# A change to a kernel

A Trainium2 kernel in raw Bass. Each change is traced through the code before it is run; then its result is given, and at the end why.

## The inputs

From the reference program:

~~~python
kernel_name = 'mk_adj_preln_d1_adj_r2_e80e70'
~~~

The reference program's inputs, by name, type and shape:

~~~text
x: float32 [2048, 256]
adj: int32 [2048, 2048]
nodemask: int32 [2048]
L0_gnn_h_target: float32 [2048, 256]
L0_gnn_ln1_scale: float32 [256]
L0_gnn_ln1_bias: float32 [256]
L0_gnn_Wq: float32 [256, 256]
L0_gnn_bq: float32 [256]
L0_gnn_Wk: float32 [256, 256]
L0_gnn_bk: float32 [256]
L0_gnn_Wv: float32 [256, 256]
L0_gnn_bv: float32 [256]
L0_gnn_Wo: float32 [256, 256]
L0_gnn_bo: float32 [256]
L0_gnn_ln2_scale: float32 [256]
L0_gnn_ln2_bias: float32 [256]
L0_gnn_W1: float32 [256, 1024]
L0_gnn_W2: float32 [1024, 256]
~~~

## The kernel

This version passes the check below. Parts that the changes do not touch are left out, as marked.

~~~python
from contextlib import ExitStack
import concourse.bass as bass
from concourse import mybir
ALU = mybir.AluOpType
ACT = mybir.ActivationFunctionType
AX = mybir.AxisListType
F32 = mybir.dt.float32
F32R = mybir.dt.float32r
I32 = mybir.dt.int32
P = 128
N = 2048
D = 256
H = 8
HD = D // H
F = 4 * D
EPS = 1e-5
NEG = 1e30
HUGE = 3e38
QSCALE = -float(HD) ** -0.5
NB = N // P
DC = D // P
FC = F // P
GT = 512
GB = GT // P
NG = N // GT
HG = P // HD
PAIR = 2 * P
NPAIR = N // PAIR
CH = 1024
# ... lines 30 to 37 left out
RING = 3
# ... lines 39 to 44 left out
PR = 4
MR = 16
CR = HG
FR = 4
POOL_LOW = (1, 3)
VECTOR_LOW = tuple(f for f in range(FC) if f not in POOL_LOW)
def program(nc, x, adj, nodemask, h_target, ln1_scale, ln1_bias, Wq, bq, Wk, bk, Wv, bv, Wo, bo,
            ln2_scale, ln2_bias, W1, W2, out):
    with ExitStack() as ctx:
        def sb(name, shape, dt=F32):
            return ctx.enter_context(nc.sbuf_tensor(name, shape, dt))
        def sem(name):
            return ctx.enter_context(nc.semaphore(name))
        parts_scr = nc.dram_tensor("parts_scr", (2, D, N), F32).ap()
        bias_scr = nc.dram_tensor("bias_scr", (D,), F32).ap()
        ctx_scr = nc.dram_tensor("ctx_scr", (D, N), F32).ap()
        ht_scr = nc.dram_tensor("ht_scr", (N, D), F32).ap()
        kst = sb("kst", [P, H, N], F32R)
        qst = sb("qst", [P, 2, H, PAIR], F32R)
        vals = sb("vals", [P, NB, D])
        prob = sb("prob", [P, PR, N])
        probT = sb("probT", [P, 2, NB, PAIR])
        mask = sb("mask", [P, 2, 2, N])
        cpart = sb("cpart", [P, CR, PAIR])
        csum = sb("csum", [P, 2, PAIR])
        cin0 = sb("cin0", [P, DC, GT])
        ident = sb("ident", [P, P])
        part_sel = sb("part_sel", [P, HD])
        head_sel_r = sb("head_sel_r", [H, D], F32R)
        minhalf = sb("minhalf", [P, MR])
        minrow = sb("minrow", [P, MR // 2])
        denrow = sb("denrow", [P, 2, 2, H])
        rden = sb("rden", [P, NB, H])
# ... lines 78 to 85 stand in the diff
        stats = sb("stats", [P, GB, 6])
        mv = sb("mv", [P, 2, GB, 2])
        vareps = sb("vareps", [P, 2, GB])
# ... lines 89 to 95 stand in the diff
        ofs = D + 3 * DC * D
# ... lines 97 to 109 stand in the diff
        ofs = 12 * GB
# ... lines 111 to 119 stand in the diff
        gelh, gell = (k1[:, s * FC * GT:(s + 1) * FC * GT].rearrange("p (c n) -> p c n", c=FC)
                      for s in range(2))
        ofs = 2 * FC * GT
        w12l = k1[:, ofs:ofs + 2 * FC * D].rearrange("p (w n) -> p w n", w=2)
        ofs += 2 * FC * D
        hidTh, hidTl = (k1[:, ofs + s * DC * GT:ofs + (s + 1) * DC * GT].rearrange("p (c n) -> p c n", c=DC)
# ... lines 126 to 128 left out
        ofs += 2 * DC * GT
        rdT = k1[0:H, ofs:ofs + 4 * GT].rearrange("p (g s n) -> p g s n", g=2, s=2)
# ... lines 131 to 143 left out
        score = [ctx.enter_context(nc.psum_tensor(f"score{i}", [P, CH], F32)) for i in range(2)]
        trA = ctx.enter_context(nc.psum_tensor("trA", [P, GT], F32))
        trB = ctx.enter_context(nc.psum_tensor("trB", [P, GT], F32))
        pv = ctx.enter_context(nc.psum_tensor("pv", [P, GT], F32))
        trC = ctx.enter_context(nc.psum_tensor("trC", [P, GT], F32))
        ring = (trA, trB, trC)
        bank = [score[0][:, 0:GT], score[0][:, GT:CH], score[1][:, 0:GT], score[1][:, GT:CH],
                trA[:, :], trB[:, :], pv[:, :], trC[:, :]]
        s_rows = sem("mask_and_biases_loaded")
        s_w1 = sem("ln1_loaded")
        s_wq = sem("query_weights_loaded")
        s_wk = sem("key_weights_loaded")
        s_wv = sem("value_weights_loaded")
# ... lines 157 to 164 stand in the diff
        s_adj0 = sem("adj_loaded0")
        s_adj1 = sem("adj_loaded1")
        s_psel = sem("part_selector_ready")
        s_biases = sem("biases_copied")
        s_zero = sem("constants_zeroed")
        s_const = sem("constants_ready")
        s_stat = sem("stats_taken")
        s_mv1 = sem("moments_x")
# ... lines 173 to 175 left out
        s_relu = sem("relu_done")
        s_xn = sem("normalised")
        s_sc = sem("scaled")
        s_tp = sem("rows_transposed")
        s_tc = sem("transposes_shifted")
        s_prj = sem("projected")
        s_vp = sem("values_projected")
        s_hi = sem("high_part")
# ... lines 184 to 192 stand in the diff
        s_bst = sem("output_bias_stored")
        s_qst = [sem(f"queries_stacked{b}") for b in range(2)]
        s_hts = sem("targets_stored")
        s_htin = sem("targets_loaded")
        s_m0 = sem("first_mask_ready")
# ... lines 198 to 204 left out
        s_evD = sem("copied_by_vector")
# ... lines 206 to 223 left out
        s_hsel = sem("head_selector_ready")
# ... lines 225 to 247 left out
        def rows(a, g):
            return a.rearrange("(b p) d -> p b d", p=P)[:, g * GB:(g + 1) * GB, :]
        def wait(eng, s, value):
            if isinstance(value, int) and value <= 0:
                return
            eng.wait_ge(s, value)
# ... lines 254 to 268 left out
        def wait_emptied(eng, i, at):
            first = isinstance(i, int) and i == 0
            before = at - RING
# ... lines 272 to 277 left out
            wait(eng, s, n if first else (i - 1) * IN_BODY[who] + n)
        block = ctx.enter_context(nc.Block())
        STEPS = [("t", 0)] + [("s", g) for g in range(NG)] + [("t", g) for g in range(1, NG)]
        SOURCES = [k for k, (kind, _) in enumerate(STEPS) if kind == "s"]
        LAST_SOURCE = SOURCES[-1]
        def is_source(k):
            return STEPS[k][0] == "s"
        def sources_until(k):
            return sum(1 for j in SOURCES if j <= k)
        def targets_until(k):
            return k + 1 - sources_until(k)
        def tokens(k):
            return xs[k // NG][:, k % NG * GB:(k % NG + 1) * GB, :]
        def turned(k):
            return turned_ring[:, k % 2, :, :]
        def slice_of(k, c):
            return ((sources_until(k) if is_source(k) else targets_until(k)) - 1) * DC + c
        def split_halves(k, c):
# ... lines 296 to 302 stand in the diff
                mask[:, b, :, :].bitcast(I32),
                adj[bass.ds(pair * PAIR, PAIR), :].rearrange("(b p) n -> p b n", p=P)).then_inc(s, 16)
        def load_queries(sp, pair, b):
            for quad in range(4):
                sp.dma_start(
                    qst[HD * quad:HD * (quad + 1), b, :, :].bitcast(F32),
                    parts_scr[QUADRANTS[quad], :, bass.ds(pair * PAIR, PAIR)].rearrange(
                        "(h d) n -> d h n", d=HD)).then_inc(s_qst[b], 16)
        @block.sync
        def _(sp):
            def load_rows(k):
                kind, g = STEPS[k]
# ... lines 315 to 332 stand in the diff
            for r, b in enumerate((bo, ln1_bias)):
                sp.dma_start(brow[:, r, :], b.rearrange("(a d) -> a d", a=1)).then_inc(s_wb, 16)
# ... lines 335 to 362 stand in the diff
                p, c = v // DC, v % DC
                pair = i * PAIRS_IN_BODY + p
                sp.wait_ge(s_sumc, i * (BU // HG) + v + 1)
                sp.nop(nofuse=True)
                sp.dma_start(ctx_scr[c * P:(c + 1) * P, bass.ds(pair * PAIR, PAIR)],
                             csum[:, v % 2, :]).then_inc(s_cst[v % 2], 16)
            def refill(i, p):
# ... lines 370 to 372 left out
                load_adj(sp, pair + 2, (s_adj0, s_adj1)[p])
# ... lines 374 to 399 left out
            sp.wait_ge(s_bst, 16)
            for dst, v in ((s2_bc, ln2_scale), (b2_bc, ln2_bias), (bo_bc, bias_scr)):
                sp.dma_start(dst, v.rearrange("(a d) -> a d", a=1).to_broadcast([P, D])).then_inc(s_w3, 16)
            sp.wait_ge(s_trA, len(SCALAR_FULLS) * NPAIR * H)
            sp.dma_start(htin, rows(ht_scr, 0)).then_inc(s_htin, 16)
            sp.wait_ge(s_pv, NPAIR * H)
# ... lines 406 to 411 left out
            for g in range(NG):
                if g >= 1:
                    sp.wait_ge(s_out, 16 * g)
                sp.dma_start(xres, rows(x, g)).then_inc(s_xr, 16)
                if g + 1 < NG:
                    sp.wait_ge(s_h2, GB * (g + 1))
                    sp.dma_start(htin, rows(ht_scr, g + 1)).then_inc(s_htin, 16)
                if g + 1 < NG:
                    sp.wait_ge(s_y2, GB * (g + 1))
                    sp.dma_start(rows(out, g), xres).then_inc(s_out, 16)
            for j in range(GB):
                sp.wait_ge(s_y2, GB * (NG - 1) + j + 1)
                sp.dma_start(rows(out, NG - 1)[:, j, :], xres[:, j, :]).then_inc(s_out, 16)
            sp.wait_ge(s_out, 16 * (NG - 1 + GB))
        @block.gpsimd
        def _(pool):
            pool.memset(ident[:], 0.0).then_inc(s_zero, 1)
            pool.memset(head_sel, 0.0).then_inc(s_zero, 1)
            pool.memset(half_neg[:], -0.5).then_inc(s_const, 1)
# ... lines 431 to 437 stand in the diff
                               in_=head_sel.rearrange("h (g d) -> h g d", d=HD),
                               compare_op=ALU.not_equal, fill=1.0, base=0,
                               pattern=[[-1, H], [0, HD]], channel_multiplier=1).then_inc(s_const, 1)
            pool.wait_ge(s_const, 1)
            PIECES = 16
# ... lines 443 to 447 left out
            def root(k):
                g = STEPS[k][1]
                pool.wait_ge(s_mv2, GB * (k + 1))
                if is_source(k):
                    pool.wait_ge(s_mv1, GB * sources_until(k))
                    small(pool.tensor_scalar(eps_x[:, k, :], mv_x[:, k, :, 1], EPS, EPS, ALU.add, ALU.mult))
                    small(pool.tensor_tensor(var_h[:, k, :], mv_h[:, k, :, 1], eps_x[:, k, :], ALU.add))
                else:
                    small(pool.tensor_scalar(var_h[:, k, :], mv_h[:, k, :, 1], EPS, None, ALU.add))
                small(pool.tensor_tensor(root_h[:, k, :], var_h[:, k, :], half_neg[:], ALU.pow))
                if k == 0:
                    pool.wait_ge(s_rowsT, 2)
                small(pool.tensor_tensor(rstd_h[:, k, :], root_h[:, k, :], nmaskf[:, g * GB:(g + 1) * GB], ALU.mult))
                small(pool.tensor_tensor(mean_r[:, k, :], mv_h[:, k, :, 0], rstd_h[:, k, :], ALU.mult))
                pool.tensor_scalar(nbias_h[:, k, :], mean_r[:, k, :], -1.0, None, ALU.mult).then_inc(s_r2, 1)
# ... lines 463 to 470 stand in the diff
                w = 2 * N // PIECES
                a = mask[:, b, :, :].rearrange("p a n -> p (a n)")[:, k * w:(k + 1) * w]
                pool.wait_ge(s, count)
                pool.nop(nofuse=True)
# ... lines 475 to 480 stand in the diff
                    p, j = t // (PCH // 2), t % (PCH // 2)
                    pp = (p - 1) % 2
                    fresh = not (last and p == 1)
                    pool.wait_ge(s_mx, i * BCH + 2 * t + 2)
                    if t >= MR // 2 or not (isinstance(i, int) and i == 0):
# ... lines 486 to 511 left out
            def add_x(g):
                for j in range(GB):
                    pool.wait_ge(s_y1, GB * g + j + 1)
                    pool.wait_ge(s_xr, 16 * (g + 1))
                    pool.tensor_tensor(xres[:, j, :], xres[:, j, :], ht2[:, g % 2 * GB + j, :], ALU.add).then_inc(s_y2, 1)
# ... lines 517 to 527 left out
            low_weights(1, s_w2s)
            for g in range(NG):
                gelu_low(g)
                if g + 1 < NG:
                    norm3(g + 1)
# ... lines 533 to 544 stand in the diff
                    t = tokens(k)[:, j, :]
                    act.activation(t, t, ACT.Identity, bias=nbias_h[:, k, j:j + 1],
                                   scale=rstd_h[:, k, j:j + 1]).then_inc(s_xn, 1)
            def high(k, c):
# ... lines 549 to 586 stand in the diff
                if t % (ROWS * H) == 0:
                    wait(act, s_den, i * PAIRS_IN_BODY + p - 1)
                a = prob[:, (t + PR // 2) % PR, :]
                act.activation(a, a, ACT.Exp, bias=minrow[:, t % (MR // 2):t % (MR // 2) + 1], scale=-1.0,
# ... lines 591 to 596 stand in the diff
                if at == 0:
                    wait(act, s_pv, i * BU + u - 1)
                wait(act, s_trA, (i * BU + u) * len(SCALAR_FULLS) + at + 1)
                c, b = j // 4, j % 4 * 4
                act.activation(
                    probT[:, u % 2, b:b + 4, c * P:(c + 1) * P],
                    ring[ring_index(u, j) % RING][:].rearrange("p (s t) -> p s t", t=P), ACT.Copy).then_inc(s_evA, 1)
            def copy_context(i, u):
                wait(act, s_pv, i * BU + u + 1)
                if u % HG == 0:
                    wait(act, s_sum, i * (BU // HG) + u // HG)
                act.activation(cpart[:, u % CR, :], pv[:, 0:PAIR], ACT.Copy).then_inc(s_ctx, 1)
# ... lines 609 to 630 left out
            def copy_rden(g):
                act.wait_ge(s_rt, g + 1)
                b = g if g < 2 else 4 + g
                act.activation(rdT[:, g % 2, 0, :], bank[b][0:H, :], ACT.Copy).then_inc(s_rtc, 1)
# ... lines 635 to 644 left out
            def mask3(g):
                for j in range(GB):
# ... lines 647 to 649 left out
                    act.activation(ht2[:, g % 2 * GB + j, :], hid[:, j, :], ACT.Copy,
                                   scale=nmaskf[:, g * GB + j:g * GB + j + 1]).then_inc(s_n3, 1)
            def copy3(g):
                for c in range(DC):
# ... lines 654 to 657 left out
                    act.activation(hidTh[:, c, :], bank[2 + c], ACT.Copy).then_inc(s_c3, 1)
            def gelu(g):
                for f in range(FC):
# ... lines 661 to 663 left out
                    for dst in (gel[:, f, :], gelh[:, f, :]):
                        act.activation(dst, bank[4 + f % 2], ACT.Gelu_apprx_tanh).then_inc(s_g, 1)
# ... lines 666 to 675 left out
        def _(dve):
            count = [0]
            def moments(k, src_stats, dst, s_dst):
                for j in range(GB):
                    dve.bn_stats(src_stats[:, j, :], tokens(k)[:, j, :]).then_inc(s_stat, 1)
                count[0] += GB
                dve.wait_ge(s_stat, count[0])
                for j in range(GB):
                    dve.bn_aggr(dst[:, k, j, :], src_stats[:, j, :]).then_inc(s_dst, 1)
            def moments_x(k):
                n = sources_until(k)
                dve.wait_ge(s_xin[k], 16)
# ... lines 688 to 770 stand in the diff
                if at == 0:
                    wait(dve, s_pv, i * BU + u - 1)
                wait(dve, s_trD, (i * BU + u) * len(VECTOR_FULLS) + at + 1)
                c, b = j // 4, j % 4 * 4
# ... lines 775 to 777 left out
            def masked_min(i, n):
                t, half = n // 2, n % 2
                p, c = n // PCH, (n % UCH) // 2
                if n % PCH == 0:
                    if isinstance(i, int) and i == 0 and n == 0:
                        dve.wait_ge(s_m0, 1)
                    else:
                        dve.wait_ge(s_m, 16 * (i * PAIRS_IN_BODY + n // PCH))
                if isinstance(i, int) and i == 0 and n == PR:
                    dve.wait_ge(s_hts, 16 * NG)
                    dve.wait_ge(s_tp, DC * len(STEPS))
                dve.wait_ge(s_qk, i * BCH + n + 1)
                dve.nop(nofuse=True)
                dve.tensor_tensor_reduce(
                    out=prob[:, (t + PR // 2) % PR, half * CH:(half + 1) * CH], in0=score[n % 2][:],
                    in1=mask[:, p % 2, c, half * CH:(half + 1) * CH], scale=1.0, scalar=HUGE,
                    op0=ALU.add, op1=ALU.min, accum_out=minhalf[:, n % MR:n % MR + 1]).then_inc(s_mx, 1)
            def copy_sum(i, v):
                wait(dve, s_sum, i * (BU // HG) + v + 1)
                wait(dve, s_cst[v % 2], 16 * (i * (BU // HG // 2) + v // 2))
                dve.tensor_copy(csum[:, v % 2, :], ring[sum_index(v) % RING][:, 0:PAIR]).then_inc(s_sumc, 1)
            def denominators(i, p):
                pair = i * PAIRS_IN_BODY + p
                wait(dve, s_exp, (pair + 1) * ROWS * H)
# ... lines 802 to 832 left out
            def normalise(g):
                dve.wait_ge(s_cin[g], 16)
                for c in range(DC):
                    dve.wait_ge(s_rb, DC * g + c + 1)
                    dve.tensor_tensor(cins[g][:, c, :], bank[2 + c], cins[g][:, c, :],
                                      ALU.mult).then_inc(s_cn, 1)
            def middle(g):
# ... lines 840 to 875 left out
                for j in range(GB):
                    dve.wait_ge(s_n1, GB * g + j + 1)
                    dve.scalar_tensor_tensor(hid[:, j, :], hid[:, j, :], rstd[:, b, j:j + 1], b2_bc,
                                             ALU.mult, ALU.add).then_inc(s_n2, 1)
            def back(g, j):
                if g >= 0:
                    dve.wait_ge(s_f2, GB * g + j + 1)
                    r = ht2[:, g % 2 * GB + j, :]
                    dve.tensor_tensor(r, bank[6 + j % 2][:, 0:D], r, ALU.add).then_inc(s_y1, 1)
# ... lines 885 to 906 left out
            for g in range(NG):
# ... lines 908 to 912 left out
                if g + 2 < NG:
                    normalise(g + 2)
                for j in range(GB - 1):
                    back(g, j)
                if g + 1 < NG:
                    hidden_low(g + 1)
                back(g, GB - 1)
# ... lines 920 to 935 stand in the diff
            def project(k, m):
                w = wqkv[:, 1 if is_source(k) else 0, :, :]
                if k == 0:
# ... lines 939 to 948 stand in the diff
                n = sources_until(k) - 1
                if n == 0:
                    pe.wait_ge(s_wv, 16)
                wait(pe, s_ve, 2 * (n - 1) + half + 1)
                for j in (2 * half, 2 * half + 1):
                    for c in range(DC):
                        mm = pe.matmul(bank[4 + half][:, j % 2 * D:(j % 2 + 1) * D],
# ... lines 956 to 998 stand in the diff
                for k in range(CH // GT):
                    at = half * CH + k * GT
                    mm = pe.matmul(score[n % 2][:, k * GT:(k + 1) * GT],
                                   qst[:, p % 2, h, c * P:(c + 1) * P], kst[:, h, at:at + GT],
                                   start=True, stop=True)
                mm.then_inc(s_qk, 1)
# ... lines 1005 to 1010 stand in the diff
                wait_emptied(pe, i, at if isinstance(i, int) and i == 0 else ring_index(u + BU, j))
                dst = ring[at % RING]
                for b in range(4):
                    col = (j % 4 * 4 + b) * P
                    mm = pe.transpose(dst[:, b * P:(b + 1) * P], prob[:, (t + PR // 2) % PR, col:col + P], ident[:])
                mm.then_inc(mine, 1)
            def context(i, u):
                h = u % H
                wait(pe, s_evD, (i * BU + u + 1) * len(VECTOR_FULLS))
                wait(pe, s_evA, (i * BU + u + 1) * len(SCALAR_FULLS))
                wait(pe, s_ctx, i * BU + u)
                for k in range(NB // HG):
                    for j in range(HG):
                        sblk = HG * k + j
                        mm = pe.matmul(pv[HD * j:HD * (j + 1), 0:PAIR], vals[:, sblk, h * HD:(h + 1) * HD],
                                       probT[:, u % 2, sblk, :], start=(k == 0), stop=(k == NB // HG - 1))
                mm.then_inc(s_pv, 1)
            def sum_parts(i, v):
                wait(pe, s_ctx, i * BU + HG * (v + 1))
                at = sum_index(v)
                if isinstance(i, int) and i == TRIPS:
                    wait(pe, s_sumc, i * (BU // HG) + v)
                else:
                    wait_emptied(pe, i, at if isinstance(i, int) else sum_index(v + BU // HG))
                for j in range(HG):
                    mm = pe.matmul(ring[at % RING][HD * j:HD * (j + 1), 0:PAIR], part_sel[:], cpart[:, j, :],
                                   start=True, stop=True)
                mm.then_inc(s_sum, 1)
            def step(i, w, first, over):
                def due(lag):
                    return not (first and w < lag) and not (over and w >= lag)
                if due(0):
                    if w % H == 0:
                        pe.wait_ge(s_qst[w // H], 64 * (i + 1))
# ... lines 1045 to 1061 left out
                if due(1):
                    turn_probs(i, w - 1, 6)
                if due(0):
                    scores(i, UCH * w + 3)
                if due(1):
# ... lines 1067 to 1076 stand in the diff
                for w in range(BU):
                    step(i, w, False, False)
            def turn_rden(g):
                b = g if g < 2 else 4 + g
                for j in range(GB):
                    mm = pe.transpose(bank[b][0:H, j * P:(j + 1) * P], rden[:, g * GB + j, :], ident[:])
                mm.then_inc(s_rt, 1)
            def spread(g):
# ... lines 1085 to 1088 left out
                for c in range(DC):
                    for part in range(2):
                        mm = pe.matmul(bank[2 + c], head_sel_r[:, c * P:(c + 1) * P], rdT[:, g % 2, part, :],
                                       start=(part == 0), stop=(part == 1))
                    mm.then_inc(s_rb, 1)
            def project_out(g):
# ... lines 1095 to 1100 left out
                for j in range(GB):
                    for c in range(DC):
                        mm = pe.matmul(bank[j // 2][:, D * (j % 2):D * (j % 2) + D],
                                       cins[g][:, c, j * P:(j + 1) * P], wo[:, c, :],
                                       start=(c == 0), stop=(c == DC - 1))
                    mm.then_inc(s_wo, 1)
            for w in range(SUM_LAG + 1):
                step(TRIPS, w, False, True)
                if w == STEP_TURN:
                    pe.wait_ge(s_mx, NPAIR * PCH)
                    pe.wait_ge(s_hsel, 1)
# ... lines 1112 to 1121 left out
            def turn3(g):
                for c in range(DC):
                    for j in range(GB):
# ... lines 1125 to 1128 left out
                        mm = pe.transpose(bank[2 + c][:, j * P:(j + 1) * P],
# ... lines 1130 to 1136 left out
            def ffn1(g):
# ... lines 1138 to 1140 left out
                for f in range(FC):
                    if g * FC + f >= 2:
                        pe.wait_ge(s_g, 2 * (g * FC + f - 1))
                    for c in range(DC):
                        at = slice(f * P, (f + 1) * P)
                        mm = split_products(bank[4 + f % 2], (w1h[:, c, at], w1l[:, c, at]),
                                            (hidTh[:, c, :], hidTl[:, c, :]), c == 0, c == DC - 1)
                    mm.then_inc(s_f1, 1)
            def ffn2(g, js):
# ... lines 1150 to 1153 left out
                for j in js:
                    if GB * g + j >= 2:
                        pe.wait_ge(s_y1, GB * g + j - 1)
                    for f in range(FC):
# ... lines 1158 to 1162 left out
                        at = slice(j * P, (j + 1) * P)
                        mm = split_products(bank[6 + j % 2][:, 0:D],
# ... lines 1165 to 1201 left out
~~~

## The check

Each version is built for the chip and then run in the instruction-level simulator with its race detector on. The run must end, and the outputs must be finite and agree with the reference within bounds. A version can fail by a data race, a semaphore race, a deadlock, NaN or inf, wrong values, a read of memory that it has not written, or a refusal by the build. The simulator fills memory that was never written with NaN and refuses most reads of bytes that still belong to an earlier tile. The race detector takes semaphore waits and drains, with what follows from them, as order. Queue order serves between TensorE's matmuls and transposes, except in the row-tile case below; on another engine it does not order a compute instruction's write after an earlier compute instruction's read, whatever the distance. It also counts as data races, when nothing orders them, two engines on one PSUM bank and 32-partition quadrant, reads included; two matmuls from different row tiles of one tiling mode into one bank and quadrant; and two Pool instructions in which different Q7 cores both read or both write the same 16 partitions, the cores being counted from each operand's start partition. A wait on an engine's compute instruction covers its earlier compute instructions. Most reads of SBUF or PSUM bytes last written under another tensor's name are refused, padding included.

## Change 1, to the kernel above

~~~diff
--- before.py
+++ after.py
@@ -78,8 +78,8 @@
         half_neg = sb("half_neg", [P, GB])
         nmask_i = sb("nmask_i", [NB, P], I32)
         nmask_r = sb("nmask_r", [NB, P])
-        bias_r = sb("bias_r", [4 * DC, P])
-        bias_c = sb("bias_c", [P, 2 * DC])
+        bias_r = sb("bias_r", [5 * DC, P])
+        bias_c = sb("bias_c", [P, 3 * DC])
         nmaskf = sb("nmaskf", [P, NB])
         kbias = sb("kbias", [P, DC])
         qbias_s = sb("qbias_s", [P, DC])
@@ -89,7 +89,7 @@
         rstd = sb("rstd", [P, 2, GB])
         xs = [prob[:, 0:2, :].rearrange("p a (b d) -> p (a b) d", d=D), probT[:, 0, :, :]]
         turned_ring = prob[:, 2, :].rearrange("p (r c n) -> p r c n", r=2, c=DC)
-        mask_bc = prob[:, 3, :]
+        mask_i = prob[:, 3, :].bitcast(I32)
         spare = probT[:, 1, :, :].rearrange("p b t -> p (b t)")
         s1_bc = spare[:, 0:D]
         wqkv = spare[:, D:D + 3 * DC * D].rearrange("p (w c n) -> p w c n", w=3, c=DC)
@@ -97,13 +97,16 @@
         wo_early = spare[:, ofs:ofs + DC * D].rearrange("p (c n) -> p c n", c=DC)
         ofs += DC * D
         brow = spare[0:1, ofs:ofs + 3 * D].rearrange("p (r n) -> p r n", r=3)
-        cspare = cpart[:, :, :].rearrange("p r t -> p (r t)")
-        head_sel = cspare[0:H, D:2 * D]
+        ofs += 3 * D
+        head_sel = spare[0:H, ofs:ofs + D]
+        ofs += D
+        small_f = spare[:, ofs:NB * PAIR]
+        rest_bm = [csum[:, :, :].rearrange("p r t -> p (r t)"), cin0[:, 0, :], cin0[:, 1, :],
+                   cpart[:, 0:2, :].rearrange("p r t -> p (r t)")]
+        bias_m = [[prob[:, 3, g * GT:(g + 1) * GT] for g in range(NG)], rest_bm]
         ring_hl = mask[:, 1, :, :].rearrange("p a n -> p (a n)").bitcast(F32R).rearrange(
             "p (r s n) -> p r s n", r=FR, s=2)
         kring = qst[:, :, :, :].rearrange("p b h t -> p (b h t)").rearrange("p (r s n) -> p r s n", r=FR, s=2)
-        stackers = kst[:, H - 2:H, N - GT:N].rearrange("p a (b s m) -> p a b s m", b=2, s=2)
-        small_f = cin0[:, :, :].rearrange("p c n -> p (c n)")
         NS = 2 * NG
         stats_x = small_f[:, 0:6 * GB].rearrange("p (b s) -> p b s", s=6)
         stats_h = small_f[:, 6 * GB:12 * GB].rearrange("p (b s) -> p b s", s=6)
@@ -111,9 +114,9 @@
         mv_x, mv_h = (small_f[:, ofs + a * NS * GB * 2:ofs + (a + 1) * NS * GB * 2].rearrange(
             "p (k b s) -> p k b s", k=NS, s=2) for a in range(2))
         ofs += 4 * NS * GB
-        eps_x, var_h, root_h, rstd_h, mean_r, nbias_h = (
+        eps_x, var_h, root_h, rstd_h, mean_r, nbias_h, nmean_x = (
             small_f[:, ofs + a * NS * GB:ofs + (a + 1) * NS * GB].rearrange("p (k b) -> p k b", k=NS)
-            for a in range(6))
+            for a in range(7))
         w12 = mask[:, 0, :, :]
         w12h = qst[:, :, :, :].rearrange("p b h t -> p b (h t)")
         k1 = kst[:, :, :].rearrange("p h n -> p (h n)")
@@ -157,8 +160,11 @@
         s_wb = sem("bias_rows_loaded")
         s_wqs = sem("query_weights_scaled")
         s_mbi = sem("mask_spread_loaded")
-        s_mb = sem("mask_spread_as_float")
+        s_mb = sem("masked_bias_ready")
+        s_neg = sem("mean_negated")
         s_ident = sem("identity_ready")
+        s_brow = sem("bias_columns_loaded")
+        s_browT = sem("bias_columns_turned")
         s_rowsf = sem("mask_as_float")
         s_rowsT = sem("mask_and_biases_turned")
         s_xin = [sem(f"group_loaded{g}") for g in range(2 * NG)]
@@ -184,9 +190,7 @@
         s_lo = sem("low_part")
         s_ve = sem("values_copied")
         s_parts = [sem(f"parts_stored{r}") for r in range(FR)]
-        s_sel = sem("spreader_ready")
-        s_stk = sem("keys_spread")
-        s_kst = sem("keys_stacked")
+        s_kst = [sem(f"keys_stacked{g}") for g in range(NG)]
         s_bo = sem("value_bias_projected")
         s_bo1 = sem("output_bias_added")
         s_bo2 = sem("output_bias_ready")
@@ -296,7 +300,10 @@
             return (kring if is_source(k) else ring_hl)[:, slice_of(k, c) % FR, :, :]
         def stored_until(n):
             return [len([q for q in range(n) if q % FR == r]) for r in range(FR)]
+        def projection(k, m):
+            return bank[(2, 6)[k % 2] + m]
         QUADRANTS = (0, 0, 1, 1)
+        KEY_QUADRANTS = (0, 1, 0, 1)
         def load_adj(sp, pair, s):
             b = 0 if s is s_adj0 else 1
             sp.dma_start(
@@ -315,18 +322,18 @@
                 sp.dma_start(tokens(k), rows(x if kind == "s" else h_target, g)).then_inc(s_xin[k], 16)
             def load_weights(j, w, s):
                 sp.dma_start(wqkv[:, j, :, :], w.rearrange("(c p) n -> p c n", p=P)).then_inc(s, 16)
+            sp.dma_start(nmask_i[:], nodemask.rearrange("(b p) -> b p", p=P)).then_inc(s_rows, 16)
             load_rows(0)
             load_rows(1)
-            sp.dma_start(nmask_i[:], nodemask.rearrange("(b p) -> b p", p=P)).then_inc(s_rows, 16)
-            for r, b in enumerate((bq, bk, ln1_bias, bv)):
-                sp.dma_start(bias_r[DC * r:DC * (r + 1), :], b.rearrange("(c p) -> c p", p=P)).then_inc(s_rows, 16)
-            sp.dma_start(s1_bc, ln1_scale.rearrange("(a d) -> a d", a=1).to_broadcast([P, D])).then_inc(s_w1, 16)
+            for r, b in enumerate((bq, bk, ln1_bias, bv, ln1_scale)):
+                sp.dma_start(bias_r[DC * r:DC * (r + 1), :], b.rearrange("(c p) -> c p", p=P)).then_inc(s_brow, 16)
             load_weights(0, Wq, s_wq)
-            sp.dma_start(mask_bc.bitcast(I32), nodemask.rearrange("(a n) -> a n", a=1).to_broadcast([P, N])
+            sp.dma_start(mask_i, nodemask.rearrange("(a n) -> a n", a=1).to_broadcast([P, N])
                          ).then_inc(s_mbi, 16)
             load_rows(2)
             load_weights(1, Wk, s_wk)
             load_weights(2, Wv, s_wv)
+            sp.dma_start(s1_bc, ln1_scale.rearrange("(a d) -> a d", a=1).to_broadcast([P, D])).then_inc(s_w1, 16)
             load_rows(3)
             load_rows(4)
             sp.dma_start(wo_early, Wo.rearrange("(c p) n -> p c n", p=P)).then_inc(s_wb, 16)
@@ -335,28 +342,44 @@
             load_adj(sp, 0, s_adj0)
             for k in range(NG + 1, len(STEPS)):
                 load_rows(k)
-            sp.wait_ge(s_bo2, 1)
-            sp.dma_start(bias_scr.rearrange("(a d) -> a d", a=1), brow[:, 2, :]).then_inc(s_bst, 16)
-            def store_target(k):
+            def stack_keys(k):
                 g = STEPS[k][1]
-                sp.wait_ge(s_sc, GB * (k + 1))
-                sp.dma_start(rows(ht_scr, g), tokens(k)).then_inc(s_hts, 16)
+                r = slice_of(k, 0) % FR
+                sp.wait_ge(s_lo, DC * (k + 1))
+                for hh in range(HG):
+                    for quad in range(4):
+                        sp.dma_start(
+                            kst[HD * quad:HD * (quad + 1), hh:H:HG, g * GT:(g + 1) * GT].bitcast(F32),
+                            kring[HD * hh:HD * (hh + 1), r:r + DC, KEY_QUADRANTS[quad], :].bitcast(F32)
+                        ).then_inc(s_kst[g], 16)
+            def store_queries(k):
+                g = STEPS[k][1]
                 for c in range(DC):
                     sp.wait_ge(s_lo, DC * k + c + 1)
-                    sp.wait_ge(s_hi, DC * k + c + 1)
                     sp.dma_start(
                         parts_scr[:, c * P:(c + 1) * P, g * GT:(g + 1) * GT].rearrange("s p n -> p s n"),
                         split_halves(k, c).bitcast(F32)).then_inc(s_parts[slice_of(k, c) % FR], 16)
+            def store_target(k):
+                sp.wait_ge(s_sc, GB * targets_until(k))
+                sp.dma_start(rows(ht_scr, STEPS[k][1]), tokens(k)).then_inc(s_hts, 16)
+            store_queries(0)
+            for k in SOURCES:
+                stack_keys(k)
             store_target(0)
-            sp.wait_ge(s_stk, H * (NG - 1))
+            for g in range(0, NG, 2):
+                sp.wait_ge(s_kst[g], 16 * 4 * HG)
             for r, n in enumerate(stored_until(DC)):
                 wait(sp, s_parts[r], 16 * n)
             load_queries(sp, 0, 0)
             for k in range(LAST_SOURCE + 1, len(STEPS)):
+                store_queries(k)
                 store_target(k)
+            sp.wait_ge(s_bo2, 1)
+            sp.dma_start(bias_scr.rearrange("(a d) -> a d", a=1), brow[:, 2, :]).then_inc(s_bst, 16)
             for r, n in enumerate(stored_until(DC * NG)):
                 sp.wait_ge(s_parts[r], 16 * n)
-            sp.wait_ge(s_stk, H * NG)
+            for g in range(1, NG, 2):
+                sp.wait_ge(s_kst[g], 16 * 4 * HG)
             load_adj(sp, 1, s_adj1)
             load_queries(sp, 1, 1)
             def store(i, v):
@@ -431,7 +454,7 @@
             pool.wait_ge(s_zero, 1)
             pool.affine_select(out=ident[:], in_=ident[:], compare_op=ALU.not_equal, fill=1.0, base=0,
                                pattern=[[-1, P]], channel_multiplier=1).then_inc(s_ident, 1)
-            pool.wait_ge(s_rows, 16 * 5)
+            pool.wait_ge(s_rows, 16)
             pool.tensor_scalar(nmask_r[:], nmask_i[:], 1.0, None, ALU.is_equal).then_inc(s_rowsf, 1)
             pool.wait_ge(s_zero, 2)
             pool.affine_select(out=head_sel.rearrange("h (g d) -> h g d", d=HD),
@@ -463,8 +486,8 @@
             def scale(k):
                 if k == 0:
                     pool.wait_ge(s_w1, 16)
-                for j in range(GB):
-                    pool.wait_ge(s_xn, GB * k + j + 1)
+                pool.wait_ge(s_tp, DC * (k + 1))
+                for j in range(GB):
                     t = tokens(k)[:, j, :]
                     pool.tensor_tensor(t, t, s1_bc, ALU.mult).then_inc(s_sc, 1)
             def convert(b, k, s, count):
@@ -475,6 +498,9 @@
                 pool.tensor_scalar(a, a.bitcast(I32), 0.0, NEG, ALU.is_equal, ALU.mult).then_inc(s_m, 1)
             for k in range(len(STEPS)):
                 root(k)
+                if k == SOURCES[1]:
+                    scale(0)
+            for k in range(LAST_SOURCE + 1, len(STEPS)):
                 scale(k)
             def body(i, last):
                 for t in range(BCH // 2):
@@ -533,12 +559,16 @@
                 add_x(g)
         @block.scalar
         def _(act):
-            act.wait_ge(s_rowsT, 1)
-            act.activation(qbias_s[:], bank[7][:, NB:NB + DC], ACT.Copy, scale=QSCALE).then_inc(s_biases, 1)
-            act.activation(kbias[:], bank[7][:, NB + DC:NB + 2 * DC], ACT.Copy).then_inc(s_biases, 1)
-            act.activation(bias_c[:], bank[7][:, NB + 2 * DC:NB + 4 * DC], ACT.Copy).then_inc(s_biases, 1)
-            act.wait_ge(s_wq, 16)
-            act.activation(wqkv[:, 0, :, :], wqkv[:, 0, :, :], ACT.Copy, scale=QSCALE).then_inc(s_wqs, 1)
+            act.wait_ge(s_browT, 1)
+            act.activation(qbias_s[:], bank[6][:, 0:DC], ACT.Copy, scale=QSCALE).then_inc(s_biases, 1)
+            act.activation(kbias[:], bank[6][:, DC:2 * DC], ACT.Copy).then_inc(s_biases, 1)
+            act.activation(bias_c[:], bank[6][:, 2 * DC:5 * DC], ACT.Copy).then_inc(s_biases, 1)
+            def relu(k):
+                n = sources_until(k)
+                act.wait_ge(s_neg, n - 1)
+                for j in range(GB):
+                    t = tokens(k)[:, j, :]
+                    act.activation(t, t, ACT.Relu, bias=nmean_x[:, k, j:j + 1]).then_inc(s_relu, 1)
             def normalise(k):
                 act.wait_ge(s_r2, k + 1)
                 for j in range(GB):
@@ -549,38 +579,35 @@
                 act.wait_ge(s_prj, DC * k + c + 1)
                 before = slice_of(k, c) - FR
                 if before >= 0 and is_source(k):
-                    act.wait_ge(s_stk, HG * (before + 1))
+                    act.wait_ge(s_kst[before // DC], 16 * 4 * HG)
                 elif before >= 0:
                     act.wait_ge(s_parts[before % FR], 16 * (before // FR + 1))
-                act.activation(split_halves(k, c)[:, 0, :], bank[2 + c], ACT.Identity,
+                act.activation(split_halves(k, c)[:, 0, :], projection(k, c), ACT.Identity,
                                bias=(kbias if is_source(k) else qbias_s)[:, c:c + 1]).then_inc(s_hi, 1)
-            def copy_stacked(k, heads):
-                at = STEPS[k][1] * GT
-                for h in heads:
-                    act.wait_ge(s_stk, H * (sources_until(k) - 1) + h + 1)
-                    act.activation(kst[:, h, at:at + GT], bank[6 + h % 2], ACT.Copy).then_inc(s_kst, 1)
             def copy_values(k, half):
                 at = STEPS[k][1] * GB + 2 * half
                 act.wait_ge(s_vp, 2 * (sources_until(k) - 1) + half + 1)
                 act.activation(vals[:, at:at + 2, :], bank[4 + half].rearrange("p (b d) -> p b d", d=D),
                                ACT.Copy).then_inc(s_ve, 1)
             normalise(0)
+            act.wait_ge(s_wq, 16)
+            act.activation(wqkv[:, 0, :, :], wqkv[:, 0, :, :], ACT.Copy, scale=QSCALE).then_inc(s_wqs, 1)
             normalise(1)
+            relu(2)
             for k in range(len(STEPS)):
-                after_source = k >= 1 and is_source(k - 1)
                 high(k, 0)
-                if after_source:
-                    copy_stacked(k - 1, (4, 5))
                 high(k, 1)
-                if after_source:
-                    copy_stacked(k - 1, (6, 7))
-                if k + 2 < len(STEPS):
+                if k in SOURCES:
+                    normalise(k + 1)
+                if 1 <= k <= 2:
+                    relu(k + 2)
+                if k == LAST_SOURCE:
                     normalise(k + 2)
                 if is_source(k):
                     copy_values(k, 0)
-                    copy_stacked(k, (0, 1))
                     copy_values(k, 1)
-                    copy_stacked(k, (2, 3))
+                if k == LAST_SOURCE:
+                    normalise(k + 3)
             def exps(i, t):
                 p, c, h = t // (ROWS * H), t % ROWS, t // ROWS % H
                 wait(act, s_nm, i * (BCH // 2) + t + 1)
@@ -591,6 +618,8 @@
                                accum_out=denrow[:, p % 2, c, h:h + 1]).then_inc(s_exp, 1)
             def copy_full(i, u, j):
                 at = SCALAR_FULLS.index(j)
+                if isinstance(i, int) and i == 0 and u == 1 and at == 0:
+                    act.wait_ge(s_bst, 16)
                 if isinstance(i, int) and i == 0 and u == 0 and at == 0:
                     act.wait_ge(s_hts, 16 * NG)
                     act.wait_ge(s_tp, DC * len(STEPS))
@@ -688,83 +717,98 @@
                 if n > 1:
                     dve.wait_ge(s_mv1, GB * (n - 1))
                 moments(k, stats_x, mv_x, s_mv1)
-            def moments_h(k):
-                n = sources_until(k)
-                if is_source(k):
-                    dve.wait_ge(s_mv1, GB * n)
+                dve.wait_ge(s_mv1, GB * n)
+                if k == SOURCES[0]:
                     for j in range(GB):
                         t = tokens(k)[:, j, :]
                         dve.tensor_scalar(t, t, mv_x[:, k, j, 0:1], 0.0, ALU.subtract, ALU.max).then_inc(s_relu, 1)
-                    dve.wait_ge(s_relu, GB * n)
+                else:
+                    dve.tensor_scalar(nmean_x[:, k, :], mv_x[:, k, :, 0], -1.0, None, ALU.mult).then_inc(s_neg, 1)
+            def moments_h(k):
+                if is_source(k):
+                    dve.wait_ge(s_relu, GB * sources_until(k))
                 else:
                     dve.wait_ge(s_xin[k], 16)
                 if k >= 1:
                     dve.wait_ge(s_mv2, GB * k)
                 moments(k, stats_h, mv_h, s_mv2)
+            def masked_bias(g):
+                if g == 0:
+                    dve.wait_ge(s_mbi, 16)
+                    dve.wait_ge(s_biases, 3)
+                for c in reversed(range(DC)):
+                    dve.tensor_scalar(bias_m[c][g], mask_i[:, g * GT:(g + 1) * GT], 1.0, bias_c[:, c:c + 1],
+                                      ALU.is_equal, ALU.mult).then_inc(s_mb, 1)
             def shift(k):
                 g = STEPS[k][1]
+                dve.wait_ge(s_mb, DC * (g + 1))
                 for c in range(DC):
                     dve.wait_ge(s_tp, DC * k + c + 1)
                     if k >= 2 and c == 0:
                         dve.wait_ge(s_prj, DC * (k - 1))
                         wait(dve, s_vp, 2 * sources_until(k - 2))
-                    dve.scalar_tensor_tensor(turned(k)[:, c, :], mask_bc[:, g * GT:(g + 1) * GT], bias_c[:, c:c + 1],
-                                             bank[c], ALU.mult, ALU.add).then_inc(s_tc, 1)
+                    dve.scalar_tensor_tensor(turned(k)[:, c, :], bank[c], bias_c[:, 2 * DC + c:2 * DC + c + 1],
+                                             bias_m[c][g], ALU.mult, ALU.add).then_inc(s_tc, 1)
             def low(k):
                 for c in range(DC):
                     dve.wait_ge(s_hi, DC * k + c + 1)
                     halves = split_halves(k, c)
-                    dve.scalar_tensor_tensor(halves[:, 1, :], bank[2 + c],
+                    dve.scalar_tensor_tensor(halves[:, 1, :], projection(k, c),
                                              (kbias if is_source(k) else qbias_s)[:, c:c + 1],
                                              halves[:, 0, :].bitcast(F32), ALU.add, ALU.subtract).then_inc(s_lo, 1)
             def output_bias():
                 dve.wait_ge(s_wb, 48)
                 dve.wait_ge(s_bo, 1)
-                dve.tensor_tensor(brow[:, 2, :], bank[6][0:1, 0:D], brow[:, 0, :], ALU.add).then_inc(s_bo1, 1)
+                dve.tensor_tensor(brow[:, 2, :], bank[4][0:1, 0:D], brow[:, 0, :], ALU.add).then_inc(s_bo1, 1)
                 dve.wait_ge(s_bo1, 1)
                 dve.tensor_tensor(brow[:, 2, :], brow[:, 2, :], brow[:, 1, :], ALU.add).then_inc(s_bo2, 1)
             dve.wait_ge(s_rowsT, 1)
-            dve.wait_ge(s_biases, 3)
             dve.tensor_copy(nmaskf[:], bank[7][:, 0:NB]).then_inc(s_rowsT, 1)
-            dve.wait_ge(s_const, 2)
-            dve.tensor_copy(head_sel_r[:], head_sel).then_inc(s_hsel, 1)
             moments_h(0)
             moments_x(1)
             moments_h(1)
-            dve.wait_ge(s_mbi, 16)
-            dve.tensor_scalar(mask_bc, mask_bc.bitcast(I32), 1.0, None, ALU.is_equal).then_inc(s_mb, 1)
-            dve.wait_ge(s_mb, 1)
+            masked_bias(0)
             shift(0)
             moments_x(2)
+            shift(1)
             moments_h(2)
-            shift(1)
-            dve.tensor_scalar(kst[:, H - 2:H, N - GT:N].rearrange("p a (c m) -> p a c m", m=P),
-                              ident[:].unsqueeze(1).unsqueeze(1).to_broadcast([P, 2, 4, P]), 0.0, None,
-                              ALU.mult).then_inc(s_sel, 1)
-            dve.wait_ge(s_sel, 1)
-            for hh in range(HG):
-                for part in range(2):
-                    to = stackers[:, hh // 2, hh % 2, part, :].rearrange("p (a b d) -> p a b d", a=2, b=2)
-                    dve.tensor_copy(to[:, :, part, :], ident[:, HD * hh:HD * (hh + 1)].unsqueeze(1).to_broadcast(
-                        [P, 2, HD])).then_inc(s_sel, 1)
+            low(0)
+            moments_x(3)
+            low(1)
+            masked_bias(1)
+            shift(2)
+            moments_h(3)
+            moments_x(4)
+            low(2)
+            masked_bias(2)
+            shift(3)
+            moments_h(4)
+            moments_h(5)
+            low(3)
+            masked_bias(3)
+            shift(4)
+            moments_h(6)
+            moments_h(7)
+            low(4)
+            dve.wait_ge(s_const, 2)
+            dve.tensor_copy(head_sel_r[:], head_sel).then_inc(s_hsel, 1)
             dve.tensor_reduce(part_sel[:], ident[:].rearrange("p (j d) -> p d j", d=HD), AX.X,
                               ALU.add).then_inc(s_psel, 1)
+            shift(5)
             output_bias()
-            for k in range(len(STEPS)):
-                low(k)
-                if k + 3 < len(STEPS) and is_source(k + 3):
-                    moments_x(k + 3)
-                if k >= 1 and k + 1 < len(STEPS):
-                    shift(k + 1)
-                if k + 3 < len(STEPS):
-                    moments_h(k + 3)
-                if k == LAST_SOURCE + 1:
-                    dve.wait_ge(s_adj0, 16)
-                    m0 = mask[:, 0, :, :].rearrange("p a n -> p (a n)")
-                    dve.tensor_scalar(m0, m0.bitcast(I32), 0.0, NEG, ALU.is_equal, ALU.mult).then_inc(s_m0, 1)
+            dve.wait_ge(s_adj0, 16)
+            m0 = mask[:, 0, :, :].rearrange("p a n -> p (a n)")
+            dve.tensor_scalar(m0, m0.bitcast(I32), 0.0, NEG, ALU.is_equal, ALU.mult).then_inc(s_m0, 1)
+            shift(6)
+            low(5)
+            shift(7)
+            low(6)
+            low(7)
             dve.wait_ge(s_prj, DC * len(STEPS))
             def copy_full(i, u, j):
                 at = VECTOR_FULLS.index(j)
+                if isinstance(i, int) and i == 0 and u == 1 and at == 0:
+                    dve.wait_ge(s_bst, 16)
                 if isinstance(i, int) and i == 0 and u == 0 and at == 0:
                     dve.wait_ge(s_hts, 16 * NG)
                     dve.wait_ge(s_tp, DC * len(STEPS))
@@ -920,16 +964,16 @@
         @block.tensor
         def _(pe):
             pe.wait_ge(s_ident, 1)
-            pe.wait_ge(s_rows, 16 * 5)
             pe.wait_ge(s_rowsf, 1)
-            pe.transpose(bank[7][:, 0:NB], nmask_r[:], ident[0:NB, 0:NB])
-            pe.transpose(bank[7][:, NB:NB + 4 * DC], bias_r[:], ident[0:4 * DC, 0:4 * DC]).then_inc(s_rowsT, 1)
+            pe.transpose(bank[7][:, 0:NB], nmask_r[:], ident[0:NB, 0:NB]).then_inc(s_rowsT, 1)
+            pe.wait_ge(s_brow, 16 * 5)
+            pe.transpose(bank[6][:, 0:5 * DC], bias_r[:], ident[0:5 * DC, 0:5 * DC]).then_inc(s_browT, 1)
             def turn(k):
                 for c in range(DC):
                     wait(pe, s_tc, DC * (k - 1) + c + 1)
                     for j in range(GB):
                         if c == 0:
-                            pe.wait_ge(s_sc, GB * k + j + 1)
+                            pe.wait_ge(s_xn, GB * k + j + 1)
                         mm = pe.transpose(bank[c][:, j * P:(j + 1) * P], tokens(k)[:, j, c * P:(c + 1) * P],
                                           ident[:])
                     mm.then_inc(s_tp, 1)
@@ -939,10 +983,12 @@
                     pe.wait_ge(s_wqs, 1)
                 if k == SOURCES[0]:
                     pe.wait_ge(s_wk, 16)
-                wait(pe, s_lo, DC * (k - 1) + m + 1)
+                    pe.wait_ge(s_rowsT, 2)
+                    pe.wait_ge(s_biases, 3)
+                wait(pe, s_lo, DC * (k - 2) + m + 1)
                 for c in range(DC):
                     pe.wait_ge(s_tc, DC * k + c + 1)
-                    mm = pe.matmul(bank[2 + m], w[:, c, m * P:(m + 1) * P], turned(k)[:, c, :],
+                    mm = pe.matmul(projection(k, m), w[:, c, m * P:(m + 1) * P], turned(k)[:, c, :],
                                    start=(c == 0), stop=(c == DC - 1))
                 mm.then_inc(s_prj, 1)
             def project_values(k, half):
@@ -956,43 +1002,37 @@
                                        turned(k)[:, c, j * P:(j + 1) * P],
                                        wqkv[:, 2, c, :], start=(c == 0), stop=(c == DC - 1))
                 mm.then_inc(s_vp, 1)
-            def stack(k, heads):
-                n = sources_until(k) - 1
-                for h in heads:
-                    pe.wait_ge(s_lo, DC * k + h // HG + 1)
-                    if n == 0 and h == 0:
-                        pe.wait_ge(s_sel, 1 + 2 * HG)
-                        pe.wait_ge(s_bo1, 1)
-                    wait(pe, s_kst, H * n + h - 1)
-                    for part in range(2):
-                        mm = pe.matmul(bank[6 + h % 2], stackers[:, h % HG // 2, h % 2, part, :],
-                                       split_halves(k, h // HG)[:, part, :], start=(part == 0), stop=(part == 1))
-                    mm.then_inc(s_stk, 1)
             def output_bias():
                 pe.wait_ge(s_wb, 48)
-                pe.wait_ge(s_biases, 3)
+                pe.wait_ge(s_ve, 2 * NG)
                 for c in range(DC):
-                    mm = pe.matmul(bank[6][0:1, 0:D], bias_c[:, DC + c:DC + c + 1], wo_early[:, c, :],
+                    mm = pe.matmul(bank[4][0:1, 0:D], bias_c[:, DC + c:DC + c + 1], wo_early[:, c, :],
                                    start=(c == 0), stop=(c == DC - 1))
                 mm.then_inc(s_bo, 1)
             turn(0)
-            for k in range(len(STEPS)):
-                after_source = k >= 1 and is_source(k - 1)
+            project(0, 0)
+            project(0, 1)
+            turn(1)
+            project(1, 0)
+            project(1, 1)
+            project_values(1, 0)
+            turn(2)
+            project_values(1, 1)
+            for k in SOURCES[1:]:
                 project(k, 0)
-                if after_source:
-                    stack(k - 1, (4, 5))
                 project(k, 1)
-                if after_source:
-                    stack(k - 1, (6, 7))
-                if k == 0:
-                    output_bias()
-                if k + 1 < len(STEPS):
-                    turn(k + 1)
-                if is_source(k):
-                    project_values(k, 0)
-                    stack(k, (0, 1))
-                    project_values(k, 1)
-                    stack(k, (2, 3))
+                turn(k + 1)
+                project_values(k, 0)
+                project_values(k, 1)
+            project(5, 0)
+            turn(6)
+            project(5, 1)
+            output_bias()
+            project(6, 0)
+            turn(7)
+            project(6, 1)
+            project(7, 0)
+            project(7, 1)
             def scores(i, n):
                 p, h, c, half = n // PCH, n // UCH % H, (n % UCH) // 2, n % 2
                 wait(pe, s_mx, i * BCH + n - 1)
@@ -1005,6 +1045,9 @@
             def turn_probs(i, u, j):
                 mine, who = (s_trD, VECTOR_FULLS) if j in VECTOR_FULLS else (s_trA, SCALAR_FULLS)
                 t = ROWS * u + j // 4
+                if isinstance(i, int) and i == 0 and u == 0 and j == 0:
+                    pe.wait_ge(s_lo, len(STEPS) * DC)
+                    pe.wait_ge(s_ve, 2 * NG)
                 if j % 4 == 0:
                     wait(pe, s_exp, i * (BCH // 2) + t + 1)
                 at = ring_index(u, j)
@@ -1067,10 +1110,12 @@
                     turn_probs(i, w - 1, 7)
                 if due(0):
                     turn_probs(i, w, 0)
-            pe.wait_ge(s_lo, len(STEPS) * DC)
-            pe.wait_ge(s_ve, 2 * NG)
+            pe.wait_ge(s_tc, len(STEPS) * DC)
+            pe.wait_ge(s_lo, (len(STEPS) - 1) * DC)
+            pe.wait_ge(s_bo1, 1)
             pe.wait_ge(s_psel, 1)
-            pe.wait_ge(s_kst, H * NG)
+            for g in range(NG):
+                pe.wait_ge(s_kst[g], 16 * 4 * HG)
             for w in range(BU):
                 step(0, w, True, False)
             with pe.Fori(1, TRIPS) as i:
~~~

### Trace

1. The diff in order.
   - `bias_r` grows to `[10, P]` and `bias_c` to `[P, 6]`.
   - `mask_i` is `prob[:, 3, :]` as int32. `bias_m[0][g]` is `prob[:, 3, g*512:(g+1)*512]` as float, and `bias_m[1]` is built from `csum`, `cin0` and `cpart`.
   - `head_sel` and `small_f` move into `probT[:, 1]`. The stackers go.
   - New semaphores are `s_neg`, `s_brow`, `s_browT` and `s_kst[g]`. `s_sel` and `s_stk` go.
   - Projections alternate between banks 2/3 and 6/7.
   - SP stacks keys by DMA and stores queries and targets separately.
   - Pool scales only target tokens, after their transposes.
   - ACT takes `relu` for sources 2 to 4, and its order changes. `copy_full` gains an `s_bst` wait.
   - DVE gains `masked_bias`, the new `shift` and a hand-written order.
   - PE turns biases in bank 6, reorders its phases, computes the output bias in bank 4 and gains waits before attention.

2. Constants: NG=4, GB=4, DC=2, H=8, HG=4, FR=4. Steps 0 to 7 are t0, s0, s1, s2, s3, t1, t2, t3, and the sources are 1 to 4. `probT[:, 1]` holds 16*256=4096 floats. `s1_bc` and `wqkv` end at 1792, `wo_early` at 2304, `brow` at 3072 and `head_sel` at 3328, so `small_f` has 768. Its contents are 48+128+7*32=400. It fits.

3. Are these carved areas overwritten too early? `copy_full` for u=1 is the first writer of `probT[:, 1]`. It waits `s_bst` 16, which follows `s_bo2`. On DVE that comes after the `head_sel` copy. Reads of `nbias_h` and of the weights finish before `s_tp` 16 and before PE's `s_lo` 16 wait in the first `turn_probs`. `s1_bc` is covered by `s_hts` 64, which follows the last scale. Closed.

4. Early banks. The mask goes to bank 7 and the biases to bank 6. ACT reads bank 6 after `s_browT`. `project(1, m)` writes banks 6/7 after `pe.wait_ge(s_rowsT, 2)` and `pe.wait_ge(s_biases, 3)`. Closed. Later, `wait(pe, s_lo, DC * (k - 2) + m + 1)` matches the two-step bank period: k=2,m=0 waits 1 and k=7,m=1 waits 12. ACT's high read precedes DVE's low read through `s_hi`, so the wait covers both. The output bias in bank 4 waits `s_ve` 8. Closed.

5. Does `masked_bias` order its own accesses? For g=0 it waits `s_mbi` 16 and `s_biases` 3. `reversed(range(DC))` gives c=1 and then c=0.
   - c=1 reads `mask_i[:, 0:512]`, which is `prob[:, 3, 0:512]`. It writes `csum` and increments `s_mb` to 1.
   - c=0 reads `mask_i[:, 0:512]` and writes `bias_m[0][0]`, which is the same `prob[:, 3, 0:512]`. It increments `s_mb` to 2.

   The reversal keeps the values right in program order, since c=1 takes its copy of the mask before c=0 replaces it. But the loop has no wait between the two. The only waits sit under `if g == 0:` before the loop, and `dve.wait_ge(s_mb, DC * (g + 1))` comes in `shift`, after both. The write of c=0 over bytes that c=1 reads is a write after a read on VectorE. By the check's rule, queue order does not order that pair.

6. Could something else order the pair? The operand `bias_c` is only read, `csum` is not touched by c=0, and no other engine's increment is waited on between them. c=0's own read and write fully coincide inside one instruction, which does not cover c=1's read. The Trainium skill's VectorE page says the per-op DRAIN is a start-to-start gap and not a data-visibility fence, so it supplies no semaphore edge. The same pair recurs for g=1 (floats 512:1024, with `cin0[:, 0, :]`), g=2 and g=3 (1536:2048, with `cpart`). The suspicion stands: a race on `prob` at each g.

7. Reuse of `bias_m` by later stages. `csum`, `cin0` and `cpart` are refilled in or after attention. PE waits `s_tc` 16 before it, covering every `shift` read. `masked_min` reaches `prob` slots 2 and 3 only after `s_qk`, behind that wait. Closed.

8. `relu` shares `s_relu` between DVE and ACT. Source 1 gives 4 from DVE and waits 4. ACT's `relu(2)` waits `s_neg` 1, issued by `moments_x(2)` after `moments_h(1)` passed its wait, so ACT cannot fill that count. After that only ACT increments, and `moments_h(2)` waits 8. Closed.

9. Deadlock walk.
   - DVE reaches `shift(0)` after ACT's biases. PE's `turn(0)` needs `s_xn`, from `normalise(0)` and Pool's `root(0)`.
   - `moments_x(2)` frees `relu(2)`, which `moments_h(2)` needs. `normalise(2)` needs `root(2)` only.
   - `relu(3)` waits `s_neg` 2 from `moments_x(3)`, which comes after `low(0)`. `low(0)` needs `high(0, c)`, already issued. `relu(4)` waits 3 from `moments_x(4)`, after `moments_h(3)`, which needs only `relu(3)`.
   - `high(3, 0)` waits `s_kst[0]` 256. `stack_keys(1)` needs `s_lo` 4, from `low(1)`.
   - At k=4 ACT runs normalise 5, 6 and 7. `moments_h(6)` and `moments_h(7)` sit after `shift(4)`, which needs only `turn(4)`. All are met.
   - DVE `output_bias` waits `s_bo`. PE issues it after `project(5, 1)`, needing `shift(5)`, which is earlier on DVE. `shift(7)` needs `s_prj` 12 and `turn(7)`. No cycle.

10. Key stacking. Each group issues 4*4 DMAs of 16, total 256, matching `16 * 4 * HG`. `hh:H:HG` picks heads hh and hh+4, matching the two c slices. Key quadrants (0,1,0,1) against query quadrants (0,0,1,1) give all four products. `load_queries(sp, 0, 0)` overwrites key slots 0 and 1, used by groups 0 and 2, and waits `s_kst` for `range(0, NG, 2)`. Buffer 1 waits for the odd groups. Closed.

11. Target scaling in place waits `s_tp` DC*(k+1), so PE has finished reading the unscaled tokens. The store waits GB*targets_until(k). The scale is folded into `shift` through `bias_c[:, 4+c]`, and the masked bias is added, so values agree in program order.

12. Weighing. Bank rotation, key DMAs, carved areas and phase order close. The one fault is in `masked_bias`: the c=0 write over `prob[:, 3, ...]` is not ordered after the c=1 read. It needs no particular schedule, since the missing edge exists on every run, and it is first met at g=0, before the first `shift`. The forecast is a reported data race on SBUF, though the values themselves would probably be right.

Verdict before the run: it fails with a data race (chance of passing: 8 in 100).

### Result

The version passed the check. It also gave the right result on a Trainium2 chip.

## Why change 1 passed

A near version failed with a data race:

~~~text
RaceCondition: Single-core race (core 0)
WRITE(probT) without proper synchronization with prior op READ(probT) that updates output_bias_stored to 16, but this WRITE only waited on output_bias_stored >= 0. The prior op is SDMA packets on HWDGE queue of SP (qSPDynamicHW) engines 0 (#103 on engine 0).
Prior Instruction I-176 :  SP DMACopy wait:S[output_bias_ready]>=1 out=[dt.float32@bias_scr_set:[[256, 1], [1, 256]]] in=[dt.float32@probT_set+6912:[[8192, 1], [1, 256]]] queue=qSPDynamicHW mode=Copy oob_is_err=True cce_op=AluOpType.bypass single_packet=False ant_dge_precooked=True  update:S[output_bias_stored]+=16
[cut]
~~~

From that version to this one:

~~~diff
--- before.py
+++ after.py
@@ -619,4 +619,6 @@
             def copy_full(i, u, j):
                 at = SCALAR_FULLS.index(j)
+                if isinstance(i, int) and i == 0 and u == 1 and at == 0:
+                    act.wait_ge(s_bst, 16)
                 if isinstance(i, int) and i == 0 and u == 0 and at == 0:
                     act.wait_ge(s_hts, 16 * NG)
@@ -806,4 +808,6 @@
             def copy_full(i, u, j):
                 at = VECTOR_FULLS.index(j)
+                if isinstance(i, int) and i == 0 and u == 1 and at == 0:
+                    dve.wait_ge(s_bst, 16)
                 if isinstance(i, int) and i == 0 and u == 0 and at == 0:
                     dve.wait_ge(s_hts, 16 * NG)
~~~

The easiest break is early reuse of `probT[:, 1]`. The bias store reads `brow[:, 2, :]` there, at float 4096 + 2304 + 512 = 6912, the message's `probT_set+6912`. This change issues that store after every `store_target`, so `s_hts` at 64 no longer speaks for it.

`copy_full` first writes that half at u=1, and j=2 and 6 cover block 11, which holds the row. `act.wait_ge(s_bst, 16)` and `dve.wait_ge(s_bst, 16)` at at == 0 put both engines' copies behind the finished read. The near version lacks exactly these waits, and its run reports a `probT` write that waited only for `output_bias_stored >= 0`. The message as printed does not name the writing engine.

Before the change the store was issued ahead of the target stores. Their strongly ordered increments likely covered it.

The deciding rule is in the message: an engine's write over the source of an SP DMA needs a wait from which that DMA's completion follows, its own semaphore's or that of a later increment that covers it.

In `masked_bias`, c=1 takes the mask before c=0 replaces it. No semaphore separates them. The checker did not count the pair; its reason is not shown, likely because c=0 itself reads those bytes. The chip run gave right values.

The trace in hindsight. Steps 5 and 6 went wrong. They took the c=0 write over `mask_i[:, g * GT:(g + 1) * GT]` as a race because no wait follows the c=1 read. It was assumed that the check's write-after-read sentence applies even when the writing instruction itself reads exactly those bytes on the same engine; the pass refutes that here.

Step 6 is right that the DRAIN passage supplies no semaphore edge, but that passage is no evidence of a race for this pair. The Trainium skill's VectorE page warns there of a later read seeing stale written data; c=0 reads nothing that c=1 wrote. Its sketch puts the last input consumed before the drain. What the code did show is that both instructions read the same 512 floats and that c=0 works in place, which left step 12's claim of a certain race on this pair unsupported.

Step 3 closed the risky place correctly with `s_bst`, but step 12 did not rank it as the riskiest access. The other counts recompute, 400 of 768 floats and 256 per key group among them.

To carry over. When a change moves a DMA that reads shared scratch behind other DMAs, check that every engine's first overwrite has a wait from which that DMA's completion follows, its own semaphore's or that of a later increment that covers it. Do not call an in-place write certain to race with an earlier same-engine read of the same bytes.
